# A change to a kernel

A Trainium2 kernel in raw Bass. Each change is traced through the code before it is run; then its result is given, and at the end why.

## The inputs

The reference program's inputs, by name, type and shape:

~~~text
x: float32 [8, 256, 256]
ctx_1024: float32 [8, 256, 256]
mask_SxS_bc0: bool [256, 256]
mask_BxSxS2_if1: int32 [8, 256, 256]
L0_xattn_Wq: float32 [256, 256]
L0_xattn_bq: float32 [256]
L0_xattn_Wk: float32 [256, 256]
L0_xattn_bk: float32 [256]
L0_xattn_Wv: float32 [256, 256]
L0_xattn_bv: float32 [256]
L0_xattn_gamma: float32 [256]
L0_xattn_beta: float32 [256]
L0_ffn_gate_w: float32 [8, 256]
L0_ffn_experts_gate_up: float32 [8, 704, 256]
L0_ffn_experts_down: float32 [8, 256, 352]
L0_ffn_shared_gate_w: float32 [704, 256]
L0_ffn_shared_up_w: float32 [704, 256]
L0_ffn_shared_down_w: float32 [256, 704]
L0_ffn_shared_expert_gate_w: float32 [1, 256]
L1_xattn_Wq: float32 [256, 256]
L1_xattn_Wk: float32 [256, 256]
L1_xattn_Wv: float32 [256, 256]
L1_xattn_hist_W: float32 [256, 512]
L1_xattn_hist_b: float32 [512]
L1_xattn_hist_ln_g: float32 [512]
L1_xattn_hist_ln_b: float32 [512]
L1_xattn_ctx_W1: float32 [512, 128]
L1_xattn_ctx_b1: float32 [128]
L1_xattn_ctx_W2: float32 [128, 1]
L1_xattn_ctx_b2: float32 [1]
L1_xattn_kg_W1: float32 [512, 256]
L1_xattn_kg_b1: float32 [256]
L1_xattn_kg_ln_g: float32 [256]
L1_xattn_kg_ln_b: float32 [256]
L1_xattn_kg_W2: float32 [256, 144]
L1_xattn_kg_b2: float32 [144]
L1_xattn_proj_W: float32 [256, 256]
L1_xattn_proj_b: float32 [256]
L1_ffn_Wg: float32 [256, 8]
L1_ffn_bg: float32 [8]
L1_ffn_W1: float32 [8, 256, 1024]
L1_ffn_b1: float32 [8, 1024]
L1_ffn_W2: float32 [8, 1024, 256]
L1_ffn_b2: float32 [8, 256]
L2_xattn_Wq: float32 [256, 256]
L2_xattn_bq: float32 [256]
L2_xattn_Wk: float32 [256, 256]
L2_xattn_bk: float32 [256]
L2_xattn_Wv: float32 [256, 256]
L2_xattn_bv: float32 [256]
L2_ffn_router_w0: float32 [256, 32]
L2_ffn_wg0: float32 [32, 256, 128]
L2_ffn_wu0: float32 [32, 256, 128]
L2_ffn_wd0: float32 [32, 128, 256]
L2_ffn_router_w1: float32 [256, 32]
L2_ffn_wg1: float32 [32, 256, 128]
L2_ffn_wu1: float32 [32, 256, 128]
L2_ffn_wd1: float32 [32, 128, 256]
L3_xattn_Wq: float32 [256, 256]
L3_xattn_bq: float32 [256]
L3_xattn_Wk: float32 [256, 256]
L3_xattn_bk: float32 [256]
L3_xattn_Wv: float32 [256, 256]
L3_xattn_bv: float32 [256]
L3_xattn_Wo: float32 [256, 256]
L3_xattn_bo: float32 [256]
L3_ffn_w_router: float32 [256, 32]
L3_ffn_w_gate: float32 [32, 256, 256]
L3_ffn_w_up: float32 [32, 256, 256]
L3_ffn_w_down: float32 [32, 256, 256]
~~~

## The kernel

This version passes the check below. Parts that the changes do not touch are left out, as marked.

~~~python
from contextlib import ExitStack
import concourse.bass as bass
from concourse import mybir
F32 = mybir.dt.float32
BF16 = mybir.dt.bfloat16
I32 = mybir.dt.int32
U32 = mybir.dt.uint32
U8 = mybir.dt.uint8
ALU = mybir.AluOpType
ACT = mybir.ActivationFunctionType
X = mybir.AxisListType.X
P = 128
B, SEQ, D = 8, 256, 256
TILES = B * SEQ // P
DC = D // P
QC = SEQ // P
HEADS, HD = 16, 16
GH = 4
# ... lines 19 to 24 left out
class Steps:
    def __init__(self, engine, semaphore):
        self.engine, self.semaphore, self.n = engine, semaphore, 0
    def done(self, instruction):
        instruction.then_inc(self.semaphore, 1)
        self.n = self.n + 1
        self.engine.wait_ge(self.semaphore, self.n)
class Core:
    def __init__(self, nc, whole):
        self.nc, self.whole = nc, whole
    def keep(self, name, shape, dtype=F32):
        return self.whole.enter_context(self.nc.sbuf_tensor(name, shape, dtype))
class Stage:
    def __init__(self, core, name):
        self.core, self.name, self.nc = core, name, core.nc
        self.stack = ExitStack()
# ... lines 41 to 48 left out
    def sb(self, name, shape, dtype=F32):
        return self.stack.enter_context(self.nc.sbuf_tensor(f"{self.name}_{name}", shape, dtype))
    def psum(self, name, shape, dtype=F32):
        return self.stack.enter_context(self.nc.psum_tensor(f"{self.name}_{name}", shape, dtype))
    def sem(self, name):
        self.sems.append(self.nc.alloc_semaphore(f"{self.name}_{name}"))
        return self.sems[-1]
# ... lines 56 to 59 left out
class RowNorm:
# ... lines 61 to 82 left out
    def scales(self, v, g):
# ... lines 84 to 86 left out
        v.scalar_tensor_tensor(self.shift[:, self.tiles(g)], self.mv[:, self.tiles(g), 0], -1.0,
                               self.rstd[:, self.tiles(g)], ALU.mult, ALU.mult).then_inc(self.scaled, 1)
    def row(self, act, t):
        act.wait_ge(self.scaled, t // self.group + 1)
        act.activation(self.xn[:, t, :], self.src[:, t, :], ACT.Identity, bias=self.shift[:, t:t + 1],
                       scale=self.rstd[:, t:t + 1]).then_inc(self.rows_ready, 1)
# ... lines 93 to 113 left out
def first_attention_stage(core, name, x, x_rows, xn, xnT, ctxT, w_dram, gain_bias, router_dram, logits, ident, ones, eps):
    W3 = 3 * DC * D
    GROUPS, GT = B // 2, 4
    with Stage(core, name) as s:
# ... lines 118 to 129 left out
        warm = s.sb("warm", [P, 2])
# ... lines 131 to 153 left out
        def bank_free(engine, norm, k):
            n = [m is norm and l == k for m, l in turns].index(True)
            if n:
                before, l = turns[n - 1]
                engine.wait_ge(before.columns_ready, l + 1)
# ... lines 159 to 267 left out
        def _(act):
# ... lines 269 to 296 left out
            for b in range(B + 2):
                if b < B:
# ... lines 299 to 301 left out
                    for qc in range(QC):
                        last = act.activation(probs[:, qc, :], ps_s[:, qc, :], ACT.Exp,
                                              bias=negmax[:, b % 2, qc:qc + 1], accum_out=total[:, b % 2, qc:qc + 1])
# ... lines 305 to 328 left out
        def _(v):
# ... lines 330 to 334 left out
            def place_value(b):
                v.wait_ge(v_projected, b + 1)
                if b >= 2:
                    v.wait_ge(mixed, b - 1)
                v.tensor_tensor(vv[:, b % 2, :, :], ps_v[:, :, :], bv[:, :].unsqueeze(1).to_broadcast([P, QC, D]),
                                ALU.add).then_inc(v_ready, 1)
# ... lines 341 to 351 left out
            def apply_post(g):
# ... lines 353 to 359 left out
                for t in range(GT * g, GT * (g + 1)):
                    v.scalar_tensor_tensor(x[:, t, :], row[:, t % GT, :], post.rstd[:, t:t + 1], x[:, t, :],
                                           ALU.mult, ALU.add).then_inc(summed, 1)
# ... lines 363 to 403 left out
class FirstRows:
# ... lines 405 to 413 left out
    def wait(self, engine, j):
        u = j % self.ahead
        engine.wait_ge(self.x_in[u], 16 * (self.past[u] + j // self.ahead + 1))
# ... lines 417 to 420 left out
def route_stage(core, name, lg, E, K, NT, tb, ones, xn, xn_dram, first, bias=None, capacity=None, factor=1.0,
                prefetch=None, late=None):
    NK, CH = TILES * K, 4
    with Stage(core, name) as s:
# ... lines 425 to 453 left out
            bias_sb = s.sb("bias", [P, E])
        block = s.block()
        @block.sync
        def _(sp):
            if bias is not None:
                sp.dma_start(bias_sb[:, :], bias.to_broadcast([P, E])).then_inc(bias_loaded, 16)
# ... lines 460 to 477 left out
        def _(act):
# ... lines 479 to 481 left out
            for c in range(NK // CH):
# ... lines 483 to 486 left out
                for n in range(0, CH, K):
                    last = act.activation(digits[:, c % 2, n:n + K, 1, :], tile_hot[:, c % 2, n:n + K, :], ACT.Copy,
                                          scale=float((CH * c + n) // K))
                last.then_inc(chunk_ready, 1)
        @block.tensor
        def _(pe):
            out = ps_tok[:, 0:2 * NT]
            pe.wait_ge(hot_ready, 1)
            flat = hot[:, :, :].rearrange("p t e -> p e t")
            pe.matmul(ps_all, tb.ones16[:, :], flat).then_inc(counted, 1)
            pe.matmul(ps_pos, tb.since[:, :], flat).then_inc(placed, 1)
# ... lines 498 to 505 left out
        def _(v):
# ... lines 507 to 518 left out
            v.tensor_tensor(ex[:, :, :], lg, over_e(top[:, :, 0]), ALU.subtract).then_inc(shifted, 1)
            v.tensor_tensor(ek[:, :, :], top[:, :, 0:K], top[:, :, 0:1].to_broadcast([P, TILES, K]),
                            ALU.subtract).then_inc(shifted, 1)
# ... lines 522 to 592 left out
            v.scalar_tensor_tensor(tb.token_of[:, 0:NT], ps_tok[:, NT:2 * NT], float(P), tokens[:, 0, :],
                                   ALU.mult, ALU.add).then_inc(token_ready, 1)
# ... lines 595 to 602 left out
def norm_route_stage(core, name, x, xn, xnT, router_dram, logits, ident, eps, prefetch):
    GT, PAIRS = 4, TILES // 2
    with Stage(core, name) as s:
        E = router_dram.shape[1] // DC
        router = s.sb("router", [P, DC, E])
        warm = s.sb("warm", [P, 1])
# ... lines 609 to 646 left out
def experts_stage(core, name, NT, rows, chunks, w_dram, tb, xn_dram, y_dram, ident, ones, biased=False, ahead=8,
# ... lines 648 to 652 left out
    with Stage(core, name) as s:
        w = s.sb("w", [P, ahead, W]) if early is None else early.w
        xg, xT = first.xg, s.sb("xT", [P, 2, DC, P])
        warm = s.sb("warm", [P, 1])
# ... lines 657 to 726 left out
        def _(act):
# ... lines 728 to 734 left out
            def nonlinear(j):
# ... lines 736 to 742 left out
                if biased:
                    for c in range(NF):
                        last = act.activation(h[:, p, c, :], ps_g[:, p, c * P:c * P + rows], ACT.Silu,
                                              bias=b1(u, c))
# ... lines 747 to 836 left out
def resident_experts_stage(core, name, NT, E, chunks, weights, slot, tb, first, xn_dram, y_dram, ident, ones,
# ... lines 838 to 843 left out
    with Stage(core, name) as s:
        xg, xT = first.xg, s.sb("xT", [P, 2, DC, P])
        warm = s.sb("warm", [P, 1])
# ... lines 847 to 944 left out
        def _(v):
# ... lines 946 to 956 left out
            def add_late(n):
# ... lines 958 to 962 left out
                v.scalar_tensor_tensor(late.x[:, t, :], late.rows[k][:, t, :], late.coef[:, n:n + 1], late.x[:, t, :],
                                       ALU.mult, ALU.add).then_inc(added, 1)
# ... lines 965 to 982 left out
def combine_norm_stage(core, name, K, tb, y_dram, x, xn, xnT, ident, eps, prefetch):
    GT, DEEP = 4, 8
    with Stage(core, name) as s:
        yg = s.sb("yg", [P, DEEP, K, D])
        warm = s.sb("warm", [P, 1])
# ... lines 988 to 1036 left out
def combine_store_stage(core, name, tb, y_dram, x, xn, out):
    GT = 4
    with Stage(core, name) as s:
# ... lines 1040 to 1050 left out
        def _(v):
            for g in range(TILES // GT):
# ... lines 1053 to 1055 left out
                for t in range(GT * g, GT * (g + 1)):
                    v.wait_ge(y_in[t], 16)
                    v.scalar_tensor_tensor(x[:, t, :], yg[:, t, :], tb.coef[:, t:t + 1], x[:, t, :],
                                           ALU.mult, ALU.add).then_inc(added, 1)
# ... lines 1060 to 1066 left out
def project_norm_stage(core, name, x, mixed, xn, xnT, w_dram, router_dram, logits, ident, eps):
    PAIRS, GT = TILES // 2, 4
    with Stage(core, name) as s:
        w, bias = s.sb("w", [P, DC * D]), s.sb("bias", [P, D])
# ... lines 1071 to 1073 left out
        warm = s.sb("warm", [P, 1])
# ... lines 1075 to 1082 left out
        def _(sp):
            sp.dma_start(bias[:, :], w_dram[0:1, DC * D:].to_broadcast([P, D])).then_inc(bias_loaded, 16)
# ... lines 1085 to 1087 left out
        def _(pool):
            pool.wait_ge(bias_loaded, 16)
            for k in range(PAIRS):
                pool.tensor_tensor(x[:, 2 * k:2 * k + 2, :], x[:, 2 * k:2 * k + 2, :],
                                   bias[:, :].unsqueeze(1).to_broadcast([P, 2, D]), ALU.add).then_inc(biased, 1)
# ... lines 1093 to 1161 left out
PLAIN, MASKED = range(2)
HALF = HEADS // 2
PIECES = 3
PRODUCTS = ((0, 0), (1, 0), (2, 0), (0, 1), (1, 1), (0, 2))
STACK = len(PRODUCTS) * HD
RUNS = tuple((HD * sum(range(n + 1, PIECES + 1)), n) for n in range(PIECES, 0, -1))
SLOTS = 4
LOOPS = 2 * B // SLOTS
VW = LANE
class HeadInputs:
    def __init__(self, s, w_dram, ctxT=None, mask=None, mask_type=I32):
        self.w_dram, self.ctxT, self.mask = w_dram, ctxT, mask
        WB = 3 * DC * D
        self.w, self.bv = s.sb("w", [P, WB + 2 * DC + D]), s.sb("bv", [P, D])
# ... lines 1176 to 1179 left out
    def load_mask(self, sp, b):
        sp.dma_start(self.mask_in[:, :, :].rearrange("p a n -> p (a n)"), self.mask[b * P:(b + 1) * P, :])\
            .then_inc(self.mask_loaded, 16)
# ... lines 1183 to 1185 left out
    def load_first(self, sp):
# ... lines 1187 to 1192 left out
        if self.mask is not None:
            self.load_mask(sp, 0)
def split_heads_stage(core, name, mode, xnT, inputs, dst, ident, ident16, ones):
    WB = 3 * DC * D
    ROUNDS = 2 * B
    masking = mode == MASKED
    stack_dmas = 2 * len(PRODUCTS)
    with Stage(core, name) as s:
        w, bv, ctx, ctx_loaded = inputs.w, inputs.bv, inputs.ctx, inputs.ctx_loaded
# ... lines 1202 to 1208 stand in the diff
        negmax, max_rest = s.sb("negmax", [P, HALF * QC]), s.sb("max_rest", [P, HALF * QC])
        max_pieces = s.sb("max_pieces", [P, P], BF16)
# ... lines 1211 to 1223 stand in the diff
        pieces_ready, scored, maxed, max_split, max_turned, rows_ready = (
            s.sem(n) for n in ("pieces_ready", "scored", "maxed", "max_split", "max_turned", "rows_ready"))
        stacked, max_placed = ([s.sem(f"{n}{r}") for r in range(SLOTS)] for n in ("stacked", "max_placed"))
        scoredT, exped, mixed, mixedT_ready, turned_back, taken, own = (
            s.sem(n) for n in ("scoredT", "exped", "mixed", "mixedT_ready", "turned_back", "taken", "own"))
        if masking:
            mask_in, mask_loaded = inputs.mask_in, inputs.mask_loaded
            mask_add = s.sb("mask_add", [P, 2, 2, QC * SEQ], BF16)
            masked = s.sb("masked", [P, 2, QC, SEQ])
            mask_ready, maskT_ready = s.sem("mask_ready"), s.sem("maskT_ready")
# ... lines 1234 to 1251 stand in the diff
        def fill_queries(engine, u):
            r = u % SLOTS
            engine.wait_ge(pieces_ready, u + 1)
# ... lines 1255 to 1268 stand in the diff
            def context(b):
# ... lines 1270 to 1283 stand in the diff
                if u + 3 < ROUNDS:
                    fill_queries(sp, u + 3)
                    fill_keys(sp, u + 3)
                if masking and u % 2 == 0 and u // 2 + 2 < B:
                    sp.wait_ge(maskT_ready, u // 2 + 2)
                    inputs.load_mask(sp, u // 2 + 2)
        @block.gpsimd
        def _(pool):
            pool.memset(vv[:, :, :, :, HD + 1:VW], 0.0)
            pool.memset(vv[:, :, :, :, HD:HD + 1], 1.0)
            pool.memset(max_pieces[:, PIECES * HALF * QC:], 0.0).then_inc(constants, 1)
            for u in range(SPLIT_BY_DVE, ROUNDS):
                split(pool, u)
        @block.tensor
        def _(pe):
            pe.wait_ge(w_loaded, 16)
            def project_query_key(u):
                b, p = divmod(u, 2)
                pe.wait_ge(ctx_loaded[b % 2], 16 * (b // 2 + 1))
                if u > 0:
                    pe.wait_ge(qk_taken, u)
                for c in range(DC):
                    pe.matmul(ps_qk[:, 0:SEQ], wq[:, c, p * P:(p + 1) * P], xnT[:, c, b * SEQ:(b + 1) * SEQ],
                              start=(c == 0), stop=(c == DC - 1))
                for c in range(DC):
                    last = pe.matmul(ps_qk[:, SEQ:2 * SEQ], wk[:, c, p * P:(p + 1) * P], ctx[:, b % 2, c, :],
                                     start=(c == 0), stop=(c == DC - 1))
                last.then_inc(projected, 1)
# ... lines 1312 to 1323 left out
            def score(u, h):
                n, r = HALF * u + h, u % SLOTS
                out = ps_m[:, h % 2, :]
                if h == 0:
                    pe.wait_ge(stacked[r], 16 * stack_dmas * (u // SLOTS + 1))
# ... lines 1329 to 1334 left out
            def turn_max(u):
                pe.wait_ge(max_split, u + 1)
                pe.wait_ge(v_placed, min(max(u + 2, 3), ROUNDS))
                pe.transpose(ps_r, max_pieces[:, :], ident16[:, :]).then_inc(max_turned, 1)
            def scoreT(u, h):
                n, r, b = HALF * u + h, u % SLOTS, u // 2
                out = ps_e[:, h % 2, :]
                if h == 0:
                    pe.wait_ge(rows_set, min(u // 2, 1) + 1)
                    pe.wait_ge(max_placed[r], 16 * (u // SLOTS + 1))
                    if masking:
                        pe.wait_ge(maskT_ready, b + 1)
# ... lines 1347 to 1386 left out
            for u in range(ROUNDS):
                if u + 4 < ROUNDS:
                    project_query_key(u + 4)
                for h in range(HALF):
                    scoreT(u, h)
                    if u + 2 < ROUNDS:
# ... lines 1393 to 1395 left out
                    if h == 2 and u + 1 < ROUNDS:
# ... lines 1397 to 1401 left out
                if u + 3 < ROUNDS:
                    project_value(u + 3, u + 2)
            mix(ROUNDS - 1, 1)
            turn_back(ROUNDS - 1)
        @block.scalar
        def _(act):
            act.activation(warm[:, :], ones[:, 0:1], ACT.Exp)
            def constant_rows(r0, r1):
                act.activation(stackK[STACK:STACK + PIECES, r0:r1, :, :].rearrange("a r j n -> a (r j n)"),
                               ones[STACK:STACK + PIECES, 0:1].to_broadcast([PIECES, (r1 - r0) * HALF * SEQ]),
                               ACT.Copy, scale=-1.0 if masking else 1.0).then_inc(rows_set, 1)
# ... lines 1413 to 1418 stand in the diff
                    act.wait_ge(turned_back, u)
                act.copy(mixedT[:, :], ps_o[:, :]).then_inc(mixedT_ready, 1)
            def place_max(u):
                r = u % SLOTS
                act.wait_ge(rows_ready, u + 1)
# ... lines 1424 to 1431 stand in the diff
            for u in range(ROUNDS):
                for h in range(HALF):
                    act.wait_ge(scoredT, HALF * u + h + 1)
# ... lines 1435 to 1440 stand in the diff
                        copy_max(u + 1)
                    if h == 3 and u + 1 < ROUNDS:
                        place_max(u + 1)
            copy_mixed(ROUNDS - 1)
        @block.vector
        def _(v):
# ... lines 1447 to 1461 stand in the diff
                if u == 0:
                    v.wait_ge(constants, 1)
                if u >= SLOTS:
                    v.wait_ge(mixed, 2 * (u - SLOTS) + 2)
                for tc in range(QC):
                    last = v.tensor_tensor(vv[:, r, tc, :, 0:HD],
                                           ps_v[:, tc * P:(tc + 1) * P].rearrange("p (j d) -> p j d", d=HD),
                                           bv[:, p * P:(p + 1) * P].rearrange("p (j d) -> p j d", d=HD), ALU.add)
                last.then_inc(v_placed, 1)
            def make_mask(which, b, ready):
                v.tensor_scalar(mask_add[:, which, b % 2, :], mask_in[:, which, :], 0.0, NEG_BIG,
                                ALU.is_equal, ALU.mult).then_inc(ready, 1)
            def masked_max(u, h):
# ... lines 1475 to 1480 left out
                for qc in range(QC):
                    m = QC * h + qc
                    last = v.tensor_tensor_reduce(out=masked[:, h % 2, qc, :],
                                                  in0=ps_m[:, h % 2, qc * SEQ:(qc + 1) * SEQ],
                                                  in1=mask_add[:, 0, b % 2, qc * SEQ:(qc + 1) * SEQ], scale=1.0,
# ... lines 1486 to 1488 left out
            def row_max(u, h):
                if masking:
                    return masked_max(u, h)
                v.wait_ge(scored, HALF * u + h + 1)
                v.tensor_reduce(negmax[:, QC * h:QC * (h + 1)],
                                ps_m[:, h % 2, :].rearrange("p (k n) -> p k n", k=QC), X,
                                ALU.max, negate=True).then_inc(maxed, 1)
            def split_max(u):
# ... lines 1497 to 1500 left out
                steps.done(v.tensor_tensor(max_rest[:, :], negmax[:, :], max_piece[0], ALU.subtract))
                steps.done(v.tensor_copy(max_piece[1], max_rest[:, :]))
                v.tensor_tensor(max_piece[2], max_rest[:, :], max_piece[1], ALU.subtract).then_inc(max_split, 1)
            def finish(u):
                b, p = divmod(u, 2)
                v.wait_ge(turned_back, u + 1)
                for n in range(2):
                    out = ps_b[:, n * SEQ:(n + 1) * SEQ].rearrange("p (q j d) -> p q j d", q=QC, j=GH)
                    last = v.reciprocal(inv[:, :, n * GH:(n + 1) * GH], out[:, :, :, HD])
                steps.done(last)
                for n in range(2):
                    out = ps_b[:, n * SEQ:(n + 1) * SEQ].rearrange("p (q j d) -> p q j d", q=QC, j=GH)
                    last = v.tensor_tensor(mixed_sb[:, :, n * GH:(n + 1) * GH, :], out[:, :, :, 0:HD],
                                           inv[:, :, n * GH:(n + 1) * GH].unsqueeze(3).to_broadcast([P, QC, GH, HD]),
                                           ALU.mult)
# ... lines 1516 to 1518 left out
                got = mixed_sb[:, :, :, :].rearrange("p q j d -> p q (j d)")
                if masking:
                    v.tensor_tensor(to, to, got, ALU.add)
                else:
                    v.tensor_copy(to, got)
            if masking:
# ... lines 1525 to 1551 stand in the diff
                    if masking and h == 2 and u % 2 == 0 and u // 2 + 1 < B:
                        make_mask(1, u // 2 + 1, maskT_ready)
                    if masking and h == 2 and u % 2 == 1 and (u + 3) // 2 < B:
                        v.wait_ge(mask_loaded, 16 * ((u + 3) // 2 + 1))
                        make_mask(0, (u + 3) // 2, mask_ready)
                    if h == 5 and u > 0:
                        finish(u - 1)
            finish(ROUNDS - 1)
def conv_heads_stage(core, name, xnT, inputs, dst, ident, ident16, ones, kernels):
    WB = 3 * DC * D
    ALL = SLOTS * HALF
    stack_dmas = 2 * len(PRODUCTS)
    def at(i, r):
        return i + r // SLOTS, r % SLOTS
    with Stage(core, name) as s:
        w, w_loaded, ctx, ctx_loaded = inputs.w, inputs.w_loaded, inputs.ctx, inputs.ctx_loaded
# ... lines 1568 to 1574 stand in the diff
        shifts, band = s.sb("shifts", [P, TAPS, P + 2]), s.sb("band", [P, 2, TAPS, P + 2])
        taps = s.sb("taps", [P, 2, HALF, TAPS * TAPS])
        sT = s.sb("sT", [P, 2, QC, SEQ + 2])
        mixes = s.sb("mixes", [P, 2, QC, SEQ])
        probs, probsT = s.sb("probs", [P, 2, QC, SEQ]), s.sb("probsT", [P, HALF, QC * SEQ])
        mixedT = s.sb("mixedT", [P, QC * SEQ])
        least = s.sb("least", [P, 2, QC])
        inv = s.sb("inv", [P, QC, HALF])
        mixed_sb = s.sb("mixed_sb", [P, QC, HALF, HD])
        warm = s.sb("warm", [P, 1])
        ps_s, ps_c, ps_t = (s.psum(n, [P, 2, 512]) for n in ("ps_s", "ps_c", "ps_t"))
        ps_p, ps_o = s.psum("ps_p", [P, 512]), s.psum("ps_o", [P, 512])
        sp_passed, split_steps = s.sem("sp_passed"), s.sem("split_steps")
        projected, v_projected, qk_taken, v_placed, pieces_ready = (
            s.sem(n) for n in ("projected", "v_projected", "qk_taken", "v_placed", "pieces_ready"))
# ... lines 1590 to 1595 left out
        stacked = [s.sem(f"stacked{r}") for r in range(SLOTS)]
        block = s.block()
        def heads(i, r, lags):
            for h in range(HALF):
                for lag, step in lags:
                    H = HALF * r + h - lag
                    if not (isinstance(i, int) and ALL * i + H < 0):
                        step(i + H // ALL, H % ALL)
                yield h
        @block.sync
        def _(sp):
            for b in range(2):
# ... lines 1608 to 1614 stand in the diff
                if not (isinstance(i, int) and u < SLOTS):
# ... lines 1616 to 1623 stand in the diff
                passed()
                sp.dma_start(ctx[:, (r // 2 + 1) % 2, :, :], xnT[:, :, dyn(b, SEQ)])\
                    .then_inc(ctx_loaded[(r // 2 + 1) % 2], 16)
            def sequence(i, r, more):
                stack(i, r)
# ... lines 1629 to 1636 stand in the diff
                sequence(i, 2, True)
            sequence(LOOPS - 1, 0, True)
            sequence(LOOPS - 1, 2, False)
        @block.tensor
        def _(pe):
            for credit in (turned, mixed, convolved):
                pe.sem_inc(credit, 2)
            pe.wait_ge(w_loaded, 16)
            def project_query_key(i, r):
# ... lines 1646 to 1648 left out
                if not (isinstance(i, int) and u < 5):
                    pe.wait_ge(taken, u - 4)
                for n, weights in enumerate((wq, wk)):
# ... lines 1652 to 1654 left out
                last.then_inc(projected, 1)
            def project_value(i, r):
                b, p = 2 * i + r // 2, r % 2
                pe.wait_ge(ctx_loaded[(r // 2) % 2], 16 * (i + 1))
                pe.wait_ge(qk_taken, SLOTS * i + r + 1)
# ... lines 1660 to 1665 left out
            def score(i, H):
                r, h, n = H // HALF, H % HALF, ALL * i + H
                if h == 0:
                    pe.wait_ge(stacked[r], 16 * stack_dmas * (i + 1))
# ... lines 1670 to 1750 left out
        def _(act):
# ... lines 1752 to 1754 left out
            def place_values(i, r):
# ... lines 1756 to 1759 left out
                act.copy(vv[:, r, :, :, 0:HD], ps_p[:, 0:QC * P].rearrange("p (t j d) -> p t j d", t=QC, d=HD))\
                    .then_inc(v_placed, 1)
            def exponential(i, H):
# ... lines 1763 to 1765 left out
                for qc in range(QC):
                    last = act.activation(probs[:, h % 2, qc, :], mixes[:, h % 2, qc, :], ACT.Exp,
                                          bias=least[:, h % 2, qc:qc + 1], scale=-1.0)
# ... lines 1769 to 1774 left out
            def copy_mixed(i, r):
                u = SLOTS * i + r
                act.wait_ge(mixed, 2 * u + 4)
                if not (isinstance(i, int) and u == 0):
                    act.wait_ge(turned_back, u)
                act.copy(mixedT[:, :], ps_o[:, :]).then_inc(mixedT_ready, 1)
            def loop(i, projections):
                for r in range(SLOTS):
                    for h in heads(i, r, ((0, exponential), (1, copy_turned))):
                        if h == 2 and not (isinstance(i, int) and SLOTS * i + r == 0):
# ... lines 1785 to 1792 stand in the diff
            loop(LOOPS - 1, 1)
            copy_turned(LOOPS - 1, ALL - 1)
            copy_mixed(LOOPS - 1, SLOTS - 1)
        @block.gpsimd
        def _(pool):
            pool.memset(vv[:, :, :, :, HD + 1:VW], 0.0)
            pool.memset(vv[:, :, :, :, HD:HD + 1], 1.0)
# ... lines 1800 to 1807 left out
            with pool.Fori(0, LOOPS) as i:
                for r in range(SLOTS):
# ... lines 1810 to 1815 left out
                    for h in range(HALF):
                        pool.wait_ge(convolved, HALF * u + h + 1)
                        pool.sem_inc(band_free, 1)
                        for dq in range(TAPS):
                            last = pool.tensor_scalar(band[:, h % 2, dq, :], shifts[:, 0, :],
                                                      taps[:, r % 2, h, dq * TAPS:dq * TAPS + 1], None, ALU.mult)
                        last.then_inc(band_begun, 1)
        @block.vector
        def _(v):
# ... lines 1825 to 1827 left out
            v.tensor_scalar(keepT[:, :, :].rearrange("p k n -> p (k n)"), mask_in[:, 1, :], -1.0, 1.0,
                            ALU.mult, ALU.add).then_inc(own, 1)
            v.tensor_scalar(mask_add[:, :, :].rearrange("p k n -> p (k n)"), mask_in[:, 0, :], -NEG_BIG, None, ALU.mult)\
# ... lines 1831 to 1835 left out
            def split(i, r, part):
                u, p = SLOTS * i + r, r % 2
                flat = lambda t: t.rearrange("p a n -> p (a n)")
                if part == 0:
                    v.wait_ge(projected, u + 1)
                    v.tensor_scalar(qk[:, 0, :], ps_p[:, 0:SEQ], w[:, WB + p:WB + p + 1], -HD ** -0.5,
                                    ALU.add, ALU.mult)
                    v.tensor_scalar(qk[:, 1, :], ps_p[:, SEQ:], w[:, WB + DC + p:WB + DC + p + 1], None,
# ... lines 1844 to 1862 stand in the diff
                v.wait_ge(scored, n + 1)
                v.wait_ge(convolved, n + 1)
                v.tensor_tensor(sT[:, h % 2, :, 1:SEQ + 1], ps_s[:, h % 2, :].rearrange("p (k n) -> p k n", k=QC),
                                keepT[:, :, :], ALU.mult).then_inc(masked, 1)
                if h == 7 and not (isinstance(i, int) and n < HALF):
                    finish(i + (H // HALF - 1) // SLOTS, (H // HALF - 1) % SLOTS)
            def widen_band(i, H):
                r, h, n = H // HALF, H % HALF, ALL * i + H
                v.wait_ge(band_begun, n + 1)
                for d in range(1, TAPS):
                    for dq in range(TAPS):
                        out, tap = band[:, h % 2, dq, :], dq * TAPS + d
                        last = v.scalar_tensor_tensor(out, shifts[:, d, :], taps[:, r % 2, h, tap:tap + 1], out,
                                                      ALU.mult, ALU.add)
# ... lines 1877 to 1879 left out
            def row_max(i, H):
                h, n = H % HALF, ALL * i + H
                v.wait_ge(convolved, n + 3)
                v.wait_ge(exped, n + 1)
                v.sem_inc(rows_passed, 1)
                for qc in range(QC):
                    last = v.tensor_tensor_reduce(out=mixes[:, h % 2, qc, :], in0=ps_c[:, h % 2, qc * SEQ:(qc + 1) * SEQ],
                                                  in1=mask_add[:, qc, :], scale=1.0, scalar=-NEG_BIG,
                                                  op0=ALU.add, op1=ALU.min, accum_out=least[:, h % 2, qc:qc + 1])
                last.then_inc(maxed, 1)
# ... lines 1890 to 1922 left out
def shared_kernels_stage(core, name, xnT, gate_logit, w_dram, x, ctxT, a, ident, ones, eps, tb, kernels):
# ... lines 1924 to 1927 left out
    CC = C // P
# ... lines 1929 to 1933 left out
    with Stage(core, name) as s:
# ... lines 1935 to 2124 left out
        def _(act):
# ... lines 2126 to 2138 left out
            def first_layer(k):
# ... lines 2140 to 2142 left out
                act.activation(a1[:, k % 2, :], ps_c[:, 0:2 * P], ACT.Gelu, bias=b1).then_inc(a1_ready, 1)
            def tail(slot):
# ... lines 2145 to 2147 left out
                elif slot == S_KG:
                    act.wait_ge(relay, KG_VAR)
                    act.activation(k_work[:, 0:1], k_mv[:, 1:2], ACT.Sqrt, bias=eps[0:B, :]).then_inc(relay, 1)
# ... lines 2151 to 2156 left out
            for slot in range(SLOT_N):
# ... lines 2158 to 2161 left out
                if slot == B:
                    act.wait_ge(aggregated, 1)
                    act.activation(std[:, :], mv[:, :, 1], ACT.Sqrt, bias=eps).then_inc(std_ready, 1)
# ... lines 2165 to 2170 left out
        def _(v):
# ... lines 2172 to 2196 left out
            def normalise(k):
                for t in (2 * k, 2 * k + 1):
                    if t >= 4:
                        v.wait_ge(gelued, t - 3)
                    v.scalar_tensor_tensor(row[:, t % 4, :], z[:, t, :], mv[:, t, 0:1], gb[:, 0, :],
                                           ALU.subtract, ALU.mult).then_inc(centred, 1)
                for t in (2 * k, 2 * k + 1):
                    v.wait_ge(centred, t + 1)
                    v.scalar_tensor_tensor(row[:, t % 4, :], row[:, t % 4, :], rstd[:, t:t + 1], gb[:, 1, :],
                                           ALU.mult, ALU.add).then_inc(normed, 1)
# ... lines 2207 to 2216 left out
            def tail(slot):
                if slot == S_COLUMNS - 1:
# ... lines 2219 to 2225 left out
                    v.tensor_tensor(pool_w[:, :, :], pool_w[:, :, :],
                                    pool_n[:, 2, :].unsqueeze(2).to_broadcast([1, B, SEQ]), ALU.mult).then_inc(relay, 1)
# ... lines 2228 to 2237 left out
                elif slot == S_TURN:
                    v.wait_ge(relay, POOLED_TURNED)
                    got = ps_a[:, 1, :].rearrange("p (c g l) -> p c g l", c=CC, g=GH)
# ... lines 2241 to 2256 left out
                elif slot == S_TAPS:
# ... lines 2258 to 2265 left out
                    v.tensor_tensor(taps[:, :, :], taps[:, :, :], over_taps(2), ALU.mult).then_inc(relay, 1)
# ... lines 2267 to 2301 left out
def build(nc, ins, outs, stages=99):
    i = ins
    with ExitStack() as whole:
        core = Core(nc, whole)
# ... lines 2306 to 2353 left out
        with Stage(core, "layer1") as layer1:
# ... lines 2355 to 2357 left out
            inputs = HeadInputs(layer1, i["heads1"], mask=i["mask1"], mask_type=U8)
# ... lines 2359 to 2363 left out
        with Stage(core, "rows1") as rows:
            first = FirstRows(rows, ahead=4)
            route_stage(core, "route1", logits[:, :, 0:8], 8, 1, NT, tb, ones, xn, xn_dram, first,
                        bias=i["router_bias1"])
            experts_stage(core, "experts1", NT, P, [P] * 8, i["experts1"], tb, xn_dram, y_dram, ident, ones,
                          biased=True, ahead=4, first=first)
        with Stage(core, "layer2") as layer2:
            inputs = HeadInputs(layer2, i["heads2"], i["ctxT"], i["mask2"])
# ... lines 2372 to 2390 left out
        with Stage(core, "layer3") as layer3:
            inputs = HeadInputs(layer3, i["heads3"], i["ctxT"])
# ... lines 2393 to 2424 left out
        E, _, F = gate.shape
# ... lines 2426 to 2433 left out
    I = g("L0_ffn_experts_down").shape[2]
# ... lines 2435 to 2487 left out
~~~

## The check

Each version is built for the chip and then run in the instruction-level simulator with its race detector on. The run must end, and the outputs must be finite and agree with the reference within bounds. A version can fail by a data race, a semaphore race, a deadlock, NaN or inf, wrong values, a read of memory that it has not written, or a refusal by the build. The simulator fills memory that was never written with NaN and refuses most reads of bytes that still belong to an earlier tile.

## Change 1, to the kernel above

~~~diff
--- before.py
+++ after.py
@@ -1202,7 +1202,7 @@
         w_loaded, bv_loaded = inputs.w_loaded, inputs.bv_loaded
         wq, wk, wv = (w[:, n * DC * D:(n + 1) * DC * D].rearrange("p (c n) -> p c n", c=DC) for n in range(3))
         qk, rest = s.sb("qk", [P, 2, SEQ]), s.sb("rest", [P, 2, SEQ])
-        pieces = s.sb("pieces", [P, 2, PIECES, 2, SEQ], BF16)
+        pieces = s.sb("pieces", [P, SLOTS, PIECES, 2, SEQ], BF16)
         stackQ, stackK = (s.sb(n, [P, SLOTS, HALF, SEQ], BF16) for n in ("stackQ", "stackK"))
         vv = s.sb("v", [P, SLOTS, QC, HALF, VW])
         probsT = s.sb("probsT", [P, HALF, QC * SEQ])
@@ -1211,13 +1211,14 @@
         max_rows = s.sb("max_rows", [PIECES * HALF * QC, P], BF16)
         mixedT = s.sb("mixedT", [P, QC * SEQ])
         inv, mixed_sb = s.sb("inv", [P, QC, HALF]), s.sb("mixed_sb", [P, QC, HALF, HD])
-        warm = s.sb("warm", [P, 1])
+        warm, scaled_bias = s.sb("warm", [P, 1]), s.sb("scaled_bias", [P, DC])
         max_piece = [max_pieces[:, n * HALF * QC:(n + 1) * HALF * QC] for n in range(PIECES)]
         ps_m, ps_e = s.psum("ps_m", [P, 2, 512]), s.psum("ps_e", [P, 2, 512])
         ps_qk, ps_o, ps_b = (s.psum(n, [P, 512]) for n in ("ps_qk", "ps_o", "ps_b"))
         ps_vr = s.psum("ps_vr", [P, 512])
         ps_v, ps_r = ps_vr[:, 0:QC * P], ps_vr[:, QC * P:QC * P + P // 2].bitcast(BF16)
-        split_steps, qk_free, rows_set = (s.sem(n) for n in ("split_steps", "qk_free", "rows_set"))
+        v_split, pool_split, qk_free, rows_set, bias_scaled = (
+            s.sem(n) for n in ("v_split", "pool_split", "qk_free", "rows_set", "bias_scaled"))
         constants = s.sem("constants")
         projected, v_projected, qk_taken, v_placed = (s.sem(n) for n in
                                                       ("projected", "v_projected", "qk_taken", "v_placed"))
@@ -1234,18 +1235,21 @@
         block = s.block()
         flat = lambda t: t.rearrange("p a n -> p (a n)")
         def split(engine, u):
+            steps, n = (v_split, u) if u < SPLIT_BY_DVE else (pool_split, u - SPLIT_BY_DVE)
             engine.wait_ge(qk_taken, u + 1)
-            if u > 1:
-                engine.wait_ge(stacked[(u - 2) % SLOTS], 16 * stack_dmas * ((u - 2) // SLOTS + 1))
-            got = pieces[:, u % 2]
-            engine.tensor_copy(flat(got[:, 0, :, :]), flat(qk[:, :, :])).then_inc(split_steps, 1)
-            engine.wait_ge(split_steps, 3 * u + 1)
+            if u >= SLOTS:
+                engine.wait_ge(stacked[u % SLOTS], 16 * stack_dmas * (u // SLOTS))
+            got = pieces[:, u % SLOTS]
+            engine.tensor_copy(flat(got[:, 0, :, :]), flat(qk[:, :, :])).then_inc(steps, 1)
+            engine.wait_ge(steps, 3 * n + 1)
             engine.tensor_tensor(flat(rest[:, :, :]), flat(qk[:, :, :]), flat(got[:, 0, :, :]), ALU.subtract)\
-                .then_inc(split_steps, 1)
-            engine.wait_ge(split_steps, 3 * u + 2)
+                .then_inc(steps, 1)
+            engine.wait_ge(steps, 3 * n + 2)
             engine.sem_inc(qk_free, 1)
-            engine.tensor_copy(flat(got[:, 1, :, :]), flat(rest[:, :, :])).then_inc(split_steps, 1)
-            engine.wait_ge(split_steps, 3 * u + 3)
+            engine.tensor_copy(flat(got[:, 1, :, :]), flat(rest[:, :, :])).then_inc(steps, 1)
+            engine.wait_ge(steps, 3 * n + 3)
+            if u > 0:
+                engine.wait_ge(pieces_ready, u)
             engine.tensor_tensor(flat(got[:, 2, :, :]), flat(rest[:, :, :]), flat(got[:, 1, :, :]),
                                  ALU.subtract).then_inc(pieces_ready, 1)
         SPLIT_BY_DVE = 2
@@ -1255,14 +1259,14 @@
             if u >= SLOTS:
                 engine.wait_ge(scoredT, HALF * (u - SLOTS + 1))
             for n, (a, _) in enumerate(PRODUCTS):
-                engine.dma_start(stackQ[n * HD:(n + 1) * HD, r, :, :], pieces[:, u % 2, a, 0, :]).then_inc(stacked[r], 16)
+                engine.dma_start(stackQ[n * HD:(n + 1) * HD, r, :, :], pieces[:, r, a, 0, :]).then_inc(stacked[r], 16)
         def fill_keys(engine, u):
             r = u % SLOTS
             engine.wait_ge(pieces_ready, u + 1)
             if u >= SLOTS:
                 engine.wait_ge(scoredT, HALF * (u - SLOTS + 1))
             for n, (_, a) in enumerate(PRODUCTS):
-                engine.dma_start(stackK[n * HD:(n + 1) * HD, r, :, :], pieces[:, u % 2, a, 1, :]).then_inc(stacked[r], 16)
+                engine.dma_start(stackK[n * HD:(n + 1) * HD, r, :, :], pieces[:, r, a, 1, :]).then_inc(stacked[r], 16)
         BY_BOTH = 2
         @block.sync
         def _(sp):
@@ -1270,14 +1274,14 @@
                 sp.wait_ge(v_projected, 2 * (b - 2) + 2)
                 inputs.load_context(sp, b)
             for u in range(3):
-                if u == 2:
-                    context(2)
                 fill_queries(sp, u)
                 if u >= BY_BOTH:
                     fill_keys(sp, u)
-            if masking:
-                sp.wait_ge(maskT_ready, 1)
-                inputs.load_mask(sp, 1)
+                if u == 0:
+                    context(2)
+                if u == 1 and masking:
+                    sp.wait_ge(maskT_ready, 1)
+                    inputs.load_mask(sp, 1)
             for u in range(ROUNDS):
                 if u % 2 and (u + 5) // 2 < B:
                     context((u + 5) // 2)
@@ -1413,6 +1417,17 @@
             def copy_max(u):
                 act.wait_ge(max_turned, u + 1)
                 act.copy(max_rows[:, :], ps_r[0:PIECES * HALF * QC, :]).then_inc(rows_ready, 1)
+            def take_query_key(u):
+                p = u % 2
+                act.wait_ge(projected, u + 1)
+                if u == 0:
+                    act.wait_ge(bias_scaled, 1)
+                else:
+                    act.wait_ge(qk_free, u)
+                act.activation(qk[:, 0, :], ps_qk[:, 0:SEQ], ACT.Identity, bias=scaled_bias[:, p:p + 1],
+                               scale=HD ** -0.5)
+                act.activation(qk[:, 1, :], ps_qk[:, SEQ:], ACT.Identity, bias=w[:, WB + DC + p:WB + DC + p + 1])\
+                    .then_inc(qk_taken, 1)
             def copy_mixed(u):
                 act.wait_ge(mixed, 2 * u + 2)
                 if u > 0:
@@ -1424,8 +1439,12 @@
                 act.dma_start(stackQ[STACK:STACK + PIECES, r, :, :].rearrange("a j (q n) -> a (j q) n", q=QC),
                               max_rows[:, :]).then_inc(max_placed[r], 16)
             constant_rows(0, SLOTS // 2)
-            for u in range(BY_BOTH):
-                fill_keys(act, u)
+            take_query_key(0)
+            take_query_key(1)
+            fill_keys(act, 0)
+            take_query_key(2)
+            fill_keys(act, 1)
+            take_query_key(3)
             constant_rows(SLOTS // 2, SLOTS)
             copy_max(0)
             place_max(0)
@@ -1435,6 +1454,8 @@
                     if u > 0:
                         act.wait_ge(mixed, 2 * (u - 1) + h // GH + 1)
                     act.activation(probsT[:, h, :], ps_e[:, h % 2, :], ACT.Exp).then_inc(exped, 1)
+                    if h == 0 and u + 4 < ROUNDS:
+                        take_query_key(u + 4)
                     if h == 1 and u > 0:
                         copy_mixed(u - 1)
                     if h == 2 and u + 1 < ROUNDS:
@@ -1447,15 +1468,7 @@
             steps = Steps(v, own)
             v.wait_ge(w_loaded, 16)
             v.wait_ge(bv_loaded, 16)
-            def take_query_key(u):
-                p = u % 2
-                v.wait_ge(projected, u + 1)
-                if u > 0:
-                    v.wait_ge(qk_free, u)
-                v.tensor_scalar(qk[:, 0, :], ps_qk[:, 0:SEQ], w[:, WB + p:WB + p + 1], HD ** -0.5,
-                                ALU.add, ALU.mult)
-                v.tensor_scalar(qk[:, 1, :], ps_qk[:, SEQ:], w[:, WB + DC + p:WB + DC + p + 1], None,
-                                ALU.add).then_inc(qk_taken, 1)
+            v.tensor_scalar(scaled_bias[:, :], w[:, WB:WB + DC], HD ** -0.5, None, ALU.mult).then_inc(bias_scaled, 1)
             def place_value(u):
                 r, p = u % SLOTS, u % 2
                 v.wait_ge(v_projected, u + 1)
@@ -1525,27 +1538,23 @@
                 v.wait_ge(mask_loaded, 16)
                 make_mask(0, 0, mask_ready)
                 make_mask(1, 0, maskT_ready)
-            for u in range(4):
-                take_query_key(u)
-                if u < SPLIT_BY_DVE:
-                    split(v, u)
-                if u > 0:
-                    place_value(u - 1)
+            for u in range(SPLIT_BY_DVE):
+                split(v, u)
+            for u in range(3):
+                place_value(u)
             for h in range(HALF):
                 row_max(0, h)
             split_max(0)
+            for h in range(HALF):
+                row_max(1, h)
             if masking:
                 v.wait_ge(mask_loaded, 32)
                 make_mask(0, 1, mask_ready)
-            for h in range(HALF):
-                row_max(1, h)
             for u in range(ROUNDS):
                 if 0 < u and u + 2 < ROUNDS:
                     place_value(u + 2)
                 if u + 1 < ROUNDS:
                     split_max(u + 1)
-                if u + 4 < ROUNDS:
-                    take_query_key(u + 4)
                 for h in range(HALF):
                     if u + 2 < ROUNDS:
                         row_max(u + 2, h)
@@ -1568,7 +1577,7 @@
         mask_in, masks_loaded = inputs.mask_in, inputs.mask_loaded
         wq, wk, wv = (w[:, n * DC * D:(n + 1) * DC * D].rearrange("p (c n) -> p c n", c=DC) for n in range(3))
         qk, rest = s.sb("qk", [P, 2, SEQ]), s.sb("rest", [P, 2, SEQ])
-        pieces = s.sb("pieces", [P, PIECES, 2, SEQ], BF16)
+        pieces = s.sb("pieces", [P, SLOTS, PIECES, 2, SEQ], BF16)
         stackQ, stackK = (s.sb(n, [STACK, SLOTS, HALF, SEQ], BF16) for n in ("stackQ", "stackK"))
         vv = s.sb("v", [P, SLOTS, QC, HALF, VW])
         keepT, mask_add = s.sb("keepT", [P, QC, SEQ]), s.sb("mask_add", [P, QC, SEQ])
@@ -1608,7 +1617,7 @@
                 sp.dma_start(ctx[:, b, :, :], xnT[:, :, b * SEQ:(b + 1) * SEQ]).then_inc(ctx_loaded[b], 16)
             def passed():
                 sp.sem_inc(sp_passed, 1)
-            def stack(i, r):
+            def stack(i, r, keys=True):
                 u = SLOTS * i + r
                 sp.wait_ge(pieces_ready, u + 1)
                 passed()
@@ -1616,8 +1625,10 @@
                     sp.wait_ge(scored, HALF * (u - SLOTS + 1))
                     passed()
                 for n, (a, b) in enumerate(PRODUCTS):
-                    sp.dma_start(stackQ[n * HD:(n + 1) * HD, r, :, :], pieces[:, a, 0, :]).then_inc(stacked[r], 16)
-                    sp.dma_start(stackK[n * HD:(n + 1) * HD, r, :, :], pieces[:, b, 1, :]).then_inc(stacked[r], 16)
+                    sp.dma_start(stackQ[n * HD:(n + 1) * HD, r, :, :], pieces[:, r, a, 0, :]).then_inc(stacked[r], 16)
+                    if keys:
+                        sp.dma_start(stackK[n * HD:(n + 1) * HD, r, :, :], pieces[:, r, b, 1, :])\
+                            .then_inc(stacked[r], 16)
             def context(i, r):
                 b = 2 * i + r // 2 + 1
                 sp.wait_ge(v_projected, 2 * (b - 1))
@@ -1629,8 +1640,8 @@
                 if more:
                     context(i, r)
                 stack(i, r + 1)
-            stack(0, 0)
-            stack(0, 1)
+            stack(0, 0, keys=False)
+            stack(0, 1, keys=False)
             sequence(0, 2, True)
             with sp.Fori(1, LOOPS - 1) as i:
                 sequence(i, 0, True)
@@ -1785,8 +1796,14 @@
                             copy_mixed(*at(i, r - 1))
                         if h == 3 and r < projections:
                             place_values(*at(i, r + 3))
+            def fill_keys(r):
+                act.wait_ge(pieces_ready, r + 1)
+                for n, (_, a) in enumerate(PRODUCTS):
+                    act.dma_start(stackK[n * HD:(n + 1) * HD, r, :, :], pieces[:, r, a, 1, :]).then_inc(stacked[r], 16)
             for r in range(3):
                 place_values(0, r)
+                if r < 2:
+                    fill_keys(r)
             loop(0, SLOTS)
             with act.Fori(1, LOOPS - 1) as i:
                 loop(i, SLOTS)
@@ -1844,19 +1861,19 @@
                                     ALU.add).then_inc(qk_taken, 1)
                 elif part == 1:
                     v.wait_ge(qk_taken, u + 1)
-                    if not (isinstance(i, int) and u == 0):
-                        v.wait_ge(stacked[(r - 1) % SLOTS], 16 * stack_dmas * (i + (r - 1) // SLOTS + 1))
-                    v.tensor_copy(flat(pieces[:, 0, :, :]), flat(qk[:, :, :])).then_inc(split_steps, 1)
+                    if not (isinstance(i, int) and u < SLOTS):
+                        v.wait_ge(stacked[r], 16 * stack_dmas * i)
+                    v.tensor_copy(flat(pieces[:, r, 0, :, :]), flat(qk[:, :, :])).then_inc(split_steps, 1)
                 elif part == 2:
                     v.wait_ge(split_steps, 3 * u + 1)
-                    v.tensor_tensor(flat(rest[:, :, :]), flat(qk[:, :, :]), flat(pieces[:, 0, :, :]), ALU.subtract)\
+                    v.tensor_tensor(flat(rest[:, :, :]), flat(qk[:, :, :]), flat(pieces[:, r, 0, :, :]), ALU.subtract)\
                         .then_inc(split_steps, 1)
                 elif part == 3:
                     v.wait_ge(split_steps, 3 * u + 2)
-                    v.tensor_copy(flat(pieces[:, 1, :, :]), flat(rest[:, :, :])).then_inc(split_steps, 1)
+                    v.tensor_copy(flat(pieces[:, r, 1, :, :]), flat(rest[:, :, :])).then_inc(split_steps, 1)
                 elif part == 4:
                     v.wait_ge(split_steps, 3 * u + 3)
-                    v.tensor_tensor(flat(pieces[:, 2, :, :]), flat(rest[:, :, :]), flat(pieces[:, 1, :, :]),
+                    v.tensor_tensor(flat(pieces[:, r, 2, :, :]), flat(rest[:, :, :]), flat(pieces[:, r, 1, :, :]),
                                     ALU.subtract).then_inc(pieces_ready, 1)
             def drop_masked(i, H):
                 h, n = H % HALF, ALL * i + H
~~~

### Trace

1. Hunks in the diff's order.
- `split_heads_stage`: `pieces` goes from 2 slots to `SLOTS` = 4. `scaled_bias` [P, 2] is new. `split_steps` becomes `v_split` and `pool_split`. `bias_scaled` is new.
- `split`: per-engine step counts, slot `u % SLOTS`, a later reuse wait on `stacked`, and `pieces_ready >= u` before the last subtract.
- `fill_queries`, `fill_keys`: read `pieces[:, r]`.
- Sync preamble: `context(2)` moves after fill 0, and the mask reload after fill 1.
- ACT gains `take_query_key`, interleaved with `fill_keys`, plus a call at h == 0 in the loop. DVE loses it and gains the `scaled_bias` op. The DVE preamble is reordered, and `make_mask(0, 1)` moves after `row_max(1, h)`.
- `conv_heads_stage`: `pieces` has 4 slots, the keys of rounds 0 and 1 move to the ACT queue, and the reuse wait of `split` changes.

2. Sizes. One slot is 3·2·256·2 = 3072 B, so the first stage grows by 6144 + 8 B per partition and the conv stage by 9216 B. The stage totals cannot be formed from the printed lines, and nothing printed shows an overflow.

3. Is `scaled_bias` written before ACT reads it? DVE waits `w_loaded`, writes it and increments `bias_scaled`. ACT waits `bias_scaled >= 1` at u = 0. The second activation reads `w` directly, and that same wait carries DVE's wait for `w_loaded`. Arithmetic: x·s + b·s equals (x + b)·s up to rounding. ACT may read PSUM and write fp32 in SBUF, and its biases are [P, 1] pointers. That closes.

4. `qk` reuse. ACT at u waits `qk_free >= u`. For u = 1 the increment follows DVE's `v_split >= 2`, after the subtract that reads `qk`. For u = 3 it follows Pool's `pool_split >= 2`. The two earlier readers of `qk`, the copy and the subtract, both end before the increment. So `qk` is guarded on every round, across the engine change too.

5. `pieces` reuse. u = 4 writes slot 0 after `stacked[0] >= 16·12·1` = 192: six query and six key DMAs, even though they come from the SP and ACT queues. u = 15 waits `stacked[3] >= 576`, three full rounds. u = 0 to 3 use fresh slots. Both fill helpers index the same r. Closed.

6. Step counts. DVE u = 0 gives n = 0 with waits 1, 2, 3, and u = 1 gives n = 1 with waits 4, 5, 6. Pool u = 2 gives n = 0 with waits 1, 2, 3, and u = 15 gives n = 13 with waits 40, 41, 42. Each semaphore now has a single incrementing engine. `pieces_ready` has two, and the wait `pieces_ready >= u` before each last subtract puts Pool's third increment after DVE's second. `qk_free` likewise: Pool's first increment needs `qk_taken >= 3`, which needs `qk_free >= 2`. No ambiguous increments appear here.

7. `rest` is still one buffer: `qk, rest = s.sb("qk", ...), s.sb("rest", [P, 2, SEQ])`. In each round step 2 writes it, and step 3 (`tensor_copy` to piece 1) and step 4 (the last subtract) read it. Is Pool's step 2 at u = 2 ordered after DVE's steps 3 and 4 at u = 1?
- Before Pool's step 2 at u = 2 stand `qk_taken >= 3` and `pool_split >= 1`. No `stacked` wait stands there, since u < SLOTS.
- `pool_split` 1 is Pool's own copy.
- `qk_taken` 3 comes from ACT's `take_query_key(2)`. ACT has by then waited `projected >= 3`, `qk_free >= 2`, and through `fill_keys(act, 0)` only `pieces_ready >= 1`.
- `qk_free` 2 is DVE's `sem_inc` after `v_split >= 5`, that is after step 2 of u = 1. Steps 3 and 4 of u = 1 are issued after it.

8. Could another path supply the order? In the old code `take_query_key(2)` was a DVE op behind `split(v, 1)` on the same FIFO queue, so `qk_taken` 3 implied those reads; the old split also waited on `stacked[0]`. That producer is now ACT. The `projected` chain goes through PE, whose printed wait is `qk_taken >= u`, again ACT. The new `pieces_ready >= 2` stands after Pool's step 3, when `rest` has already been overwritten, so it protects only the last subtract and the counter. The preamble of Pool holds memsets and no DVE wait. Step 3 of DVE's u = 1 increments `v_split` to 6, which only DVE waits for; step 4 raises `pieces_ready` to 2, which Pool waits for too late. The Trainium skill's architecture overview says the engines are independent and ordered only through semaphores. So Pool's write of `rest` at u = 2 and DVE's two reads at u = 1 have no order.

9. Does timing hide it? DVE's copy and subtract of 512 elements run beside ACT's two activations and Pool's 512-element copy, so the write may usually land after the reads. That makes the values likely right, but it is no ordering edge, and the race detector is on. Later rounds are Pool after Pool, and there Pool's wait `pool_split >= 3n + 1`, on a copy issued behind the previous round's reads of `rest`, stands before the write and covers them, so the hazard belongs to the handover at u = 2.

10. Deadlock at the preamble. ACT take(1) needs `qk_free` 1, given by DVE before it needs `qk_taken` 2. Take(2) needs DVE's split 1. Take(3) needs Pool's split 2 step 2, which needs only take(2). Sync `context(2)` needs `v_projected` 2, raised by PE's `project_value(1)`, which needs `place_value(0)` after the DVE splits, which do not depend on Sync. `load_mask(1)` needs `maskT_ready` 1, given by DVE before any split. `make_mask(0, 1)` still precedes `row_max(2, h)`, its first reader. PE's preamble is left out; no printed cycle appears.

11. Conv stage. `pieces` for r is reused at i ≥ 1 after `stacked[r] >= 192·i`, which counts ACT's six key DMAs and SP's six query DMAs of i = 0. `stack(0, 2)` and later keep `keys=True`, so no half is missing or doubled. `rest` stays on DVE alone. Nothing new fails there.

12. Weighing: steps 7 and 8 give a missing order that holds on every schedule, whatever the timing. Space remains an unseen total, and deadlock has no printed cycle. The forecast is that the race detector reports `rest`, written by Pool in round 2 against DVE's reads in round 1.

Verdict before the run: it fails with a data race (chance of passing: 9 in 100).

### Result

The version failed with a data race.

~~~text
RaceCondition: Single-core race (core 0)
WRITE(heads2_rest) without proper synchronization with prior op READ(heads2_rest) which is DVE instruction #2400, but this WRITE is only synchronized with DVE instructions through #2398.
Prior Instruction I-18359 : DVE TensorTensor wait:S[heads2_pieces_ready]>=1 out=[dt.bfloat16@heads2_pieces_set+2560:[[6144, 128], [1, 512]]] in=[dt.float32@heads2_rest_set:[[512, 128], [1, 512]], dt.bfloat16@heads2_pieces_set+2048:[[6144, 128], [1, 512]]] op=AluOpType.subtract  update:S[heads2_pieces_ready]++1
Current Instruction I-15973 :  PL TensorTensor wait:S[heads2_pool_split]>=1 out=[dt.float32@heads2_rest_set:[[512, 128], [1, 512]]] in=[dt.float32@heads2_qk_set:[[512, 128], [1, 512]], dt.bfloat16@heads2_pieces_set+3072:[[6144, 128], [1, 512]]] op=AluOpType.subtract  update:S[heads2_pool_split]++1
~~~

## Trying a fix

Steps 7 and 8 name this fault: I-18359, #2400, is DVE's last round 1 subtract, and I-15973 is Pool's round 2 write of `rest`, synchronised only through #2398. The existing `pieces_ready >= u` wait must stand before that write; there it still orders the last subtracts.

~~~diff
--- before.py
+++ after.py
@@ -1243,4 +1243,6 @@
             engine.tensor_copy(flat(got[:, 0, :, :]), flat(qk[:, :, :])).then_inc(steps, 1)
             engine.wait_ge(steps, 3 * n + 1)
+            if u > 0:
+                engine.wait_ge(pieces_ready, u)
             engine.tensor_tensor(flat(rest[:, :, :]), flat(qk[:, :, :]), flat(got[:, 0, :, :]), ALU.subtract)\
                 .then_inc(steps, 1)
@@ -1249,6 +1251,4 @@
             engine.tensor_copy(flat(got[:, 1, :, :]), flat(rest[:, :, :])).then_inc(steps, 1)
             engine.wait_ge(steps, 3 * n + 3)
-            if u > 0:
-                engine.wait_ge(pieces_ready, u)
             engine.tensor_tensor(flat(got[:, 2, :, :]), flat(rest[:, :, :]), flat(got[:, 1, :, :]),
                                  ALU.subtract).then_inc(pieces_ready, 1)
~~~

Pool in round 2 now waits for `pieces_ready >= 2`, raised by #2400, before it writes `rest`; DVE's copy stands earlier on the same queue. In other rounds the wait asks only for the same engine's previous increment, so no cycle arises. Counts and space stay the same. What remains is a second fault hidden in the conv stage or in left-out preambles, which this report did not reach; a pass is clearly the likelier outcome. Chance of passing: 88 in 100.

The patched version passed the check.

The pass confirms that the missing order at the handover of `rest` was the only fault the check finds here; the patched version was not run on a chip. The patch cures it. It gives up only the overlap that was the fault: Pool's first subtract of round 2 can no longer run beside DVE's copy to piece 1 or its last subtract of round 1. The awaited subtract itself waits `v_split >= 6`, so the wait covers the copy too.

## Why change 1 failed

An engine's overwrite of a shared scratch buffer must be ordered, directly or through other engines' waits, after the reads on the other engine; this follows from engines being ordered only through semaphores, as the Trainium skill's architecture overview says. Before the change the shared `split_steps` >= 7 also counted DVE's six increments, and DVE's own queue put `take_query_key(2)` behind `split(v, 1)`. A chip could corrupt piece 2 (or piece 1) of round 1; how often was not measured.

The trace in hindsight. The forecast was right. Step 7 decided it, and step 8 closed the other paths. The copy of round 1 is likely unordered as well as the reported subtract. Step 8 is right about the DVE queue, but the old wait on `stacked[0]` that it adds followed only the DMAs of round 0 and did not order DVE's reads of round 1. Step 11 is too wide where it counts six key DMAs from ACT for every r: that holds for slots 0 and 1, while SP issues all twelve for slots 2 and 3; the count of 192 is right for all four. Step 9 on timing is a guess, not run. Step 10 rested partly on PE's left-out preamble, and step 2 could not form the space total; the result shows that the build took the space, and the patched version's pass settles the deadlock doubt for its own wait order.

To carry over. When a producer moves to another engine and a shared step counter is split per engine, recheck every scratch buffer handed between the engines: the waits before its first overwrite must, directly or through other engines, cover all its earlier readers, not merely the readers of the input.
